# A change to a kernel

A Trainium2 kernel in Tile for eight cores. Each change is traced through the code before it is run; then its result is given, and at the end why.

## The inputs

From the reference program:

~~~python
kernel_name = 'mk_sandwich_d1_jaxref_r4_2019e7'
~~~

The reference program's inputs, by name, type and shape, before any split over the cores:

~~~text
L0_attn_x: bfloat16 [4, 1024, 512]
L0_attn_w_qkv: bfloat16 [1536, 512]
L0_attn_b_qkv: bfloat16 [1536]
L0_attn_w_out: bfloat16 [512, 512]
L0_attn_b_out: bfloat16 [512]
L0_ffn_router_weight: bfloat16 [8, 512]
L0_ffn_gate_up_proj: bfloat16 [8, 704, 512]
L0_ffn_down_proj: bfloat16 [8, 512, 352]
L0_ffn_sh_gate_w: bfloat16 [1408, 512]
L0_ffn_sh_up_w: bfloat16 [1408, 512]
L0_ffn_sh_down_w: bfloat16 [512, 1408]
L0_ffn_shared_gate_w: bfloat16 [1, 512]
~~~

## The kernel

This version passes the check below. Parts that the changes do not touch are left out, as marked.

~~~python
import math
import ml_dtypes
import numpy as np
from concourse import bass, mybir
from concourse.libnrt import PhysicalAddress, get_dma_mask_from_physical, logical_to_physical_core_id
ALL = ("core_a", "core_b", "hbm")
BF = mybir.dt.bfloat16
HF = mybir.dt.float16
F32 = mybir.dt.float32
U32 = mybir.dt.uint32
I32 = mybir.dt.int32
ACT = mybir.ActivationFunctionType
ALU = mybir.AluOpType
AX = mybir.AxisListType
RG = [list(range(8))]
EPS = 1e-5
NT = 15
ROW = 514
FAR = 1 << 20
def input_shard_spec():
    return {
        "L0_attn_x": (("core_a", "core_b"), "hbm", None),
        "L0_ffn_gate_up_proj": (ALL, None, None),
        "L0_ffn_down_proj": (ALL, None, None),
        "L0_ffn_sh_gate_w": (ALL, None),
        "L0_ffn_sh_up_w": (ALL, None),
        "L0_ffn_sh_down_w": (ALL, None),
    }
def _consts():
# ... lines 30 to 35 left out
    mask = np.zeros((128, 4, 4, 128))
# ... lines 37 to 50 left out
    ones_h = np.ones((128, 128), hf)
    hfc = np.concatenate(
        [ident_h, qdec.reshape(128, 512).astype(hf), upper, ones_h, mask.reshape(128, 2048).astype(hf)], axis=1
    )
    bfc = np.eye(128).astype(ml_dtypes.bfloat16)
    odd = np.zeros((128, 8))
    odd[:, 1::2] = 1.0
    iota8 = np.tile(np.arange(8.0), (128, 1))
    e = np.arange(8)
    tri = np.tile(((e[None, :] < e[:, None]) * 1.0).reshape(1, 64), (128, 1))
    thr = np.tile(np.arange(4) * 128.0, (128, 1))
    jv = np.tile(np.arange(16.0), (128, 1))
    fc = np.concatenate([lamn.reshape(128, 512), kdec, odd, iota8, tri, thr, jv], axis=1).astype(np.float32)
    pair = (np.arange(2)[None, :, None] * 512 + np.arange(4)[None, None, :] * 128 + np.arange(128)[:, None, None])
    pair = pair.reshape(128, 8).astype(np.uint32)
    init = np.zeros((128, ROW // 2), np.uint32)
    init[:, ROW // 2 - 1] = FAR
    return hfc, bfc, fc, pair, init
def kernel(tc, ins, outs):
    nc = tc.nc
    PE = mybir.EngineType.PE
# ... lines 72 to 79 left out
    hS = nc.dram_tensor("hS", [NT * 128, ROW], HF)
    yD = nc.dram_tensor("yD", [1024, 512], BF)
# ... lines 82 to 85 left out
    ):
        att_cm = tc.sbuf_pool(name="att", bufs=1)
        att = att_cm.__enter__()
        pid = nc.vector.partition_id()
        def psum(shape, dt, name):
            return ps.tile(shape, dt, tag="ps", name=name)
        def psum2(shape, dt, name):
            return ps.tile(shape, dt, tag="sc", name=name)
        order = tc.manual_schedule()
        order.__enter__()
        xs = per.tile([128, 4, 512], BF, name="xs")
        xv = x[:, :, :].rearrange("a (t p) h -> p (a t) h", p=128)
        nc.sync.dma_start(out=xs[:, 0:2], in_=xv[:, 0:2])
        nc.sync.dma_start(out=xs[:, 2:4], in_=xv[:, 2:4])
        hfc = per.tile([128, 2944], HF, name="hfc_s")
        nc.sync.dma_start(out=hfc[:, 0:128], in_=hfc_d[:, 0:128])
        b12 = att.tile([12, 128], BF, name="b12")
        nc.scalar.dma_start(out=b12[:], in_=ins["L0_attn_b_qkv"][:].rearrange("(a b) -> a b", a=12))
        bfc = per.tile([128, 128], BF, name="bfc_s")
        nc.scalar.dma_start(out=bfc[:], in_=bfc_d[:, :])
        wqkv = per.tile([128, 4, 1536], BF, tag="wqkv", name="wqkv")
# ... lines 107 to 109 left out
        vbias = att.tile([128, 512], BF, name="vbias")
        nc.sync.dma_start(out=vbias[:], in_=ins["L0_attn_b_qkv"][1024:1536].unsqueeze(0).broadcast_to([128, 512]))
        fc = per.tile([128, 512 + 16 + 8 + 8 + 64 + 4 + 16], F32, name="fc_s")
        nc.sync.dma_start(out=fc[:], in_=fc_d[:, :])
        nc.sync.dma_start(out=hfc[:, 128:2944], in_=hfc_d[:, 128:2944])
        m_gu = att.tile([128, 4, 2, 176], BF, name="m_gu")
        nc.sync.dma_start_transpose(out=m_gu[:, :, 0, :], in_=ins["L0_ffn_sh_gate_w"][:, :])
        nc.sync.dma_start_transpose(out=m_gu[:, :, 1, :], in_=ins["L0_ffn_sh_up_w"][:, :])
        m_egu = att.tile([128, 4, 704], BF, name="m_egu")
        nc.sync.dma_start_transpose(out=m_egu[:], in_=ins["L0_ffn_gate_up_proj"][0, :, :])
        m_sd = per.tile([128, 11, 64], BF, name="m_sd")
        nc.sync.dma_start_transpose(out=m_sd[:], in_=ins["L0_ffn_sh_down_w"][:, :])
        wout = att.tile([128, 4, 512], BF, name="wout")
        nc.sync.dma_start_transpose(out=wout[:], in_=ins["L0_attn_w_out"][:, :])
        ednat = att.tile([128, 4, 352], BF, name="ednat")
# ... lines 125 to 127 left out
        rwn = att.tile([9, 512], BF, name="rwn")
        nc.sync.dma_start(out=rwn[0:8, :], in_=ins["L0_ffn_router_weight"][:, :])
        nc.sync.dma_start(out=rwn[8:9, :], in_=ins["L0_ffn_shared_gate_w"][:, :])
        obias = att.tile([1, 512], BF, name="obias")
        nc.sync.dma_start(out=obias[:], in_=ins["L0_attn_b_out"][:].rearrange("(a b) -> a b", a=1))
        pairt = per.tile([128, 8], U32, name="pairt")
        nc.sync.dma_start(out=pairt[:], in_=pair_d[:, :])
        initt = att.tile([128, ROW // 2], U32, name="initt")
        nc.sync.dma_start(out=initt[:], in_=init_d[:, :])
        ident = hfc[:, 0:128]
        qdec = hfc[:, 128:640].rearrange("p (g c) -> p g c", g=4)
        upper = hfc[:, 640:768]
        ones_h = hfc[:, 768:896]
        mask = hfc[:, 896:2944].rearrange("p (a b) -> p a b", a=4)
# ... lines 142 to 145 left out
        tri = fc[:, 544:608].rearrange("p (a b) -> p a b", a=8)
        thr = fc[:, 608:612]
        jv = fc[:, 612:628]
        neghalf = per.tile([128, 4], F32, name="neghalf")
        nc.gpsimd.memset(neghalf[:], -0.5)
        ones = per.tile([1, 128], BF, name="ones")
        nc.gpsimd.memset(ones[:], 1.0)
        bd = att.tile([128, 4, 4, 128], HF, name="bd")
        nc.gpsimd.memset(bd[:], 0.0)
        sloc = att.tile([128, 5, 128], F32, name="sloc")
        nc.gpsimd.memset(sloc[:, 0, :], 0.0)
        nc.scalar.activation(neghalf[:, 3:4], neghalf[:, 0:1], ACT.Copy)
        warm = psum([128, 512], F32, "warm")
        for _ in range(10):
            nc.tensor.matmul(warm[:], bd[:, 0, 0, :], bd[:, 0].rearrange("p g f -> p (g f)"), start=True, stop=True)
        a_gu = per.tile([128, 8, 8, 176], BF, name="a_gu")
        a_egu = per.tile([128, 8, 4, 704], BF, name="a_egu")
        a_ed = per.tile([128, 8, 3, 512], BF, name="a_ed")
        a_st = per.tile([128, 8, 128], HF, name="a_st")
        m_ed = att.tile([128, 3, 512], BF, name="m_ed")
        m_st = per.tile([128, 128], HF, name="m_st")
        def rstd_of(var, rstd, k):
            ve = wk.tile([128, k], F32, tag=f"ve{k}", name="ve")
            nc.vector.tensor_scalar_add(ve[:], var, EPS)
            nc.gpsimd.tensor_tensor(out=rstd, in0=ve[:], in1=neghalf[:, 0:k], op=ALU.pow)
        def stats(src, mv):
            st = wk.tile([128, 6], F32, tag="st", name="st", bufs=4)
            nc.vector.bn_stats(out=st[:], in_=src)
            nc.vector.bn_aggr(out=mv, in_=st[:])
        u = per.tile([128, 4, 512], F32, name="u")
        sh2 = per.tile([128, 4], F32, name="sh2")
        hT = per.tile([128, 4, 512], HF, name="hT")
        rw_s = per.tile([128, 4, 16], BF, name="rw_s")
        sig = per.tile([128, 4], F32, name="sig")
        w12 = per.tile([128, 2, 4], F32, name="w12")
        posu = per.tile([128, 2, 4], U32, name="posu")
        ej = per.tile([1, 16], I32, name="ej")
        if True:
            zk = att.tile([128, 2 * 4 * ROW], HF, tag="zk", name="zk")
            zT = zk[:, 0:2048].rearrange("p (a b) -> p a b", a=4)
            kd = zk[:, 2048:4096].rearrange("p (a b) -> p a b", a=4)
            mv1 = att.tile([128, 4, 2], F32, name="mv1")
            rs1 = att.tile([128, 4], F32, name="rs1")
            zs = []
            def znorm(t):
                z = wk.tile([128, 512], HF, tag="z", name="z", bufs=4)
                nc.vector.tensor_scalar(
                    out=z[:], in0=xs[:, t, :], scalar1=mv1[:, t, 0:1], scalar2=rs1[:, t : t + 1],
                    op0=ALU.subtract, op1=ALU.mult,
                )
                zs.append(z)
# ... lines 197 to 210 left out
            sems = cc.sems
            def bcast(k, dst, src, pattern, cc=cc, sems=sems):
                inc = cc.remote_dma_broadcast_einops(dst, src, remote_sem=sems[k], repeat=pattern)
                cc.wait_inc(sems[k], inc, acquire=[dst])
            bt = psum2([128, 12], BF, "bt")
            nc.tensor.transpose(bt[:], b12[:], bfc[0:12, 0:12])
            bcol = att.tile([128, 12], F32, name="bcol")
            nc.scalar.copy(bcol[:], bt[:])
            for t in range(4):
                tp = psum([128, 4, 128], HF, "tp")
                for hc in range(4):
                    nc.tensor.transpose(tp[:, hc, :], zs[t][:, hc * 128 : hc * 128 + 128], ident)
                nc.scalar.copy(zT[:, :, t * 128 : t * 128 + 128], tp[:])
            qT = att.tile([128, 4, 512], HF, name="qT")
            qdT = att.tile([128, 4, 512], HF, name="qdT")
            kT = att.tile([128, 4, 512], HF, name="kT")
            vv = att.tile([128, 4, 512], HF, name="vv")
            for g in range(4):
                pk = psum2([128, 512], F32, "pk")
                for hc in range(4):
                    nc.tensor.matmul(
                        pk[:], wqkv[:, hc, 512 + g * 128 : 640 + g * 128], zT[:, hc, :], start=hc == 0, stop=hc == 3
                    )
                nc.scalar.activation(kT[:, g, :], pk[:], ACT.Identity, bias=bcol[:, 4 + g : 5 + g])
            def vproj(t):
                pv = psum([128, 512], F32, "pv")
                for hc in range(4):
                    nc.tensor.matmul(
                        pv[:], zT[:, hc, t * 128 : t * 128 + 128], wqkv[:, hc, 1024:1536], start=hc == 0, stop=hc == 3
                    )
                nc.vector.tensor_tensor(out=vv[:, t, :], in0=pv[:], in1=vbias[:], op=ALU.add)
            def kdecay(n):
                tk = psum2([128, 16, 32], HF, "tk")
                for g in range(4):
                    nc.tensor.transpose(
                        tk[:, 4 * g : 4 * g + 4, :].rearrange("p a b -> p (a b)"), kT[:, g, n * 128 : n * 128 + 128], ident
                    )
                nc.vector.tensor_tensor(
                    out=kd[:, n, :].rearrange("p (h d) -> p h d", h=16),
                    in0=tk[:],
                    in1=kdec.unsqueeze(2).broadcast_to([128, 16, 32]),
                    op=ALU.mult,
                )
            def qproj(g):
                pq = psum([128, 512], F32, "pq")
                for hc in range(4):
                    nc.tensor.matmul(
                        pq[:], wqkv[:, hc, g * 128 : g * 128 + 128], zT[:, hc, :], start=hc == 0, stop=hc == 3
                    )
                nc.scalar.activation(qT[:, g, :], pq[:], ACT.Identity, bias=bcol[:, g : g + 1])
            def qdecay(g):
                nc.vector.tensor_tensor(
                    out=qdT[:, g, :].rearrange("p (n c) -> p n c", n=4),
                    in0=qT[:, g, :].rearrange("p (n c) -> p n c", n=4),
                    in1=qdec[:, g : g + 1, :].broadcast_to([128, 4, 128]),
                    op=ALU.mult,
                )
# ... lines 268 to 283 left out
            for n in range(1, 4):
                tmp = wk.tile([128, 128], F32, tag="stmp", name="stmp")
# ... lines 286 to 290 left out
            par = att.tile([128, 1], F32, name="par")
# ... lines 292 to 298 left out
            mvo = att.tile([128, 4, 2], F32, name="mvo")
            r2 = att.tile([128, 4], F32, name="r2")
            mvu = att.tile([128, 4, 2], F32, name="mvu")
            r3 = att.tile([128, 4], F32, name="r3")
            sTms, oaccs, aTs, pos_ = {}, {}, {}, {}
            def scores(n):
                cs = slice(n * 128, n * 128 + 128)
                sTm = sTms[n] = att.tile([128, 4, 512], HF, tag="sTm", name="sTm", bufs=2)
                sc = [psum2([128, 4, 128], F32, f"sc{j}") for j in range(4)]
                for j in range(4):
                    rw = slice(32 * j, 32 * j + 32)
                    for g in range(4):
                        nc.tensor.matmul(sc[j][:, g, :], kT[rw, g, cs], qT[rw, g, cs], start=True, stop=True)
                for j in range(4):
                    src = sc[j][:].rearrange("p g c -> p (g c)")
                    if j:
                        raw = att.tile([128, 512], HF, tag="raw", name="raw", bufs=2)
                        nc.scalar.copy(raw[:], src)
                        nc.vector.tensor_tensor(out=sTm[:, j, :], in0=raw[:], in1=mask[:, j, :], op=ALU.mult)
                    else:
                        nc.vector.tensor_tensor(out=sTm[:, j, :], in0=src, in1=mask[:, j, :], op=ALU.mult)
            def intra(n):
                oacc = oaccs[n] = psum([128, 4, 128], F32, "oacc")
                for j in range(4):
                    for g in range(4):
                        h = 4 * g + j
                        nc.tensor.matmul(
                            oacc[32 * j : 32 * j + 32, g, :],
                            vv[:, n, h * 32 : h * 32 + 32],
                            sTms[n][:, j, g * 128 : g * 128 + 128],
                            start=g == 0, stop=False, skip_group_check=True,
                        )
            def states():
                carry = att.tile([128, 4, 128], F32, name="carry")
                nc.vector.scalar_tensor_tensor(
                    out=carry[:],
                    in0=a_st[:, bass.ds(pid & 6, 1), :].broadcast_to([128, 4, 128]),
                    scalar=par[:],
                    in1=lamn.rearrange("p (n f) -> p n f", n=4),
                    op0=ALU.mult, op1=ALU.mult,
                )
                nc.vector.tensor_add(carry[:], carry[:], sloc[:, 0:4])
                for j in range(4):
                    rw = slice(32 * j, 32 * j + 32)
                    dst = bd[rw].rearrange("p n g f -> p (n g) f")[:, :, 32 * j : 32 * j + 32]
                    src = carry[rw].rearrange("p n (g d) -> p (n g) d", g=4)
                    if j % 2:
                        nc.vector.tensor_copy(dst, src)
                    else:
                        nc.scalar.copy(dst, src)
            def inter(n):
                cs = slice(n * 128, n * 128 + 128)
                for g in range(4):
                    nc.tensor.matmul(
                        oaccs[n][:, g, :], bd[:, n, g, :], qdT[:, g, cs], start=False, stop=g == 3, skip_group_check=True
                    )
                aT = aTs[n] = att.tile([128, 4, 128], HF, tag="aT", name="aT", bufs=2)
                nc.scalar.copy(aT[:], oaccs[n][:])
            def proj(t):
                po = pos_[t] = psum([128, 512], F32, "po")
                nc.tensor.matmul(po[:], ones[:], obias[:], start=True, stop=False)
                for g in range(4):
                    nc.tensor.matmul(po[:], aTs[t][:, g, :], wout[:, g, :], start=False, stop=g == 3)
                stats(po[:], mvo[:, t, :])
                rstd_of(mvo[:, t, 1:2], r2[:, t : t + 1], 1)
            def resid(t):
                nc.vector.scalar_tensor_tensor(
                    out=u[:, t, :], in0=pos_[t][:], scalar=r2[:, t : t + 1], in1=xs[:, t, :], op0=ALU.mult, op1=ALU.add
                )
                stats(u[:, t, :], mvu[:, t, :])
                rstd_of(mvu[:, t, 1:2], r3[:, t : t + 1], 1)
            nms = {}
            def norm(t):
                nm = wk.tile([128, 1], F32, tag="nm", name="nm")
                nc.vector.scalar_tensor_tensor(
                    out=nm[:], in0=mvu[:, t, 0:1], scalar=-1.0, in1=r3[:, t : t + 1], op0=ALU.mult, op1=ALU.mult
                )
                nc.scalar.activation(
                    hrow[:, 0, t, 0:512], u[:, t, :], ACT.Identity, bias=nm[:], scale=r3[:, t : t + 1]
                )
                nc.vector.scalar_tensor_tensor(
                    out=sh2[:, t : t + 1], in0=mvo[:, t, 0:1], scalar=-1.0, in1=r2[:, t : t + 1],
                    op0=ALU.mult, op1=ALU.mult,
                )
                nc.gpsimd.tensor_copy(hrow[:, 1, t, 0:512], hrow[:, 0, t, 0:512])
            def htrans(t):
                tp2 = psum([128, 4, 128], HF, "tp2")
                for hc in range(4):
                    nc.tensor.transpose(tp2[:, hc, :], hrow[:, 0, t, hc * 128 : hc * 128 + 128], ident)
                nc.scalar.copy(hT[:, :, t * 128 : t * 128 + 128], tp2[:])
            gv = a_gu[:].rearrange("p a r k -> p a (r k)")
            acts = []
            def shared_gu(half, lo, hi):
                if not acts:
                    acts.append(per.tile([128, 11, 512], BF, tag="wqkv", name="act"))
                act = acts[0]
                ts = slice(half * 256, half * 256 + 256)
                for b in range(lo, hi):
                    bs = slice(b * 128, b * 128 + 128)
                    pg = psum2([128, 256], F32, "pg")
                    pu = psum2([128, 256], F32, "pu")
                    for hc in range(4):
                        nc.tensor.matmul(pg[:], gv[:, 2 * hc, bs], hT[:, hc, ts], start=hc == 0, stop=hc == 3)
                    for hc in range(4):
                        nc.tensor.matmul(pu[:], gv[:, 2 * hc + 1, bs], hT[:, hc, ts], start=hc == 0, stop=hc == 3)
                    sg = wk.tile([128, 256], BF, tag="sg", name="sg", bufs=2)
                    nc.scalar.activation(sg[:], pg[:], ACT.Silu)
                    nc.vector.tensor_mul(act[:, b, ts], pu[:], sg[:])
            def own_down():
                for b, lo in enumerate((0, 128, 224)):
                    td = psum([128, 4, 128], BF, "td")
                    for a in range(4):
                        nc.tensor.transpose(td[:, a, :], ednat[:, a, lo : lo + 128], bfc[:])
                    nc.scalar.copy(m_ed[:, b, :], td[:].rearrange("p a b -> p (a b)"))
                nc.gpsimd.memset(m_ed[0:32, 2, :], 0.0)
                rT = psum([128, 4, 16], BF, "rT")
                for hc in range(4):
                    nc.tensor.transpose(rT[:, hc, 0:9], rwn[:, hc * 128 : hc * 128 + 128], bfc[0:9, 0:9])
                nc.scalar.copy(rw_s[:, :, 0:9], rT[:, :, 0:9])
            hrow_t = att.tile([128, 2 * 4 * ROW], HF, tag="zk", name="hrow")
            hrow = hrow_t[:].rearrange("p (k t r) -> p k t r", k=2, t=4)
            nc.gpsimd.tensor_copy(
                hrow.rearrange("p k t r -> p (k t) r")[:, :, 512:514].bitcast(U32), pairt[:].unsqueeze(2)
            )
            scores(0)
            own_down()
            scores(1)
            intra(0)
            states()
            nc.scalar.dma_start(
                out=hS[:, :].rearrange("(j p) r -> p j r", p=128),
                in_=initt[:].bitcast(HF).unsqueeze(1).broadcast_to([128, NT, ROW]),
            )
            scores(2)
            inter(0)
            intra(1)
            proj(0)
            inter(1)
            bcast(2, a_egu[:], m_egu[:], "R p a k -> S p R a k")
            bcast(3, a_ed[:], m_ed[:], "R p a k -> S p R a k")
            scores(3)
            resid(0)
            intra(2)
# ... lines 442 to 447 left out
            inter(3)
            norm(1)
            htrans(0)
            resid(2)
            proj(3)
            htrans(1)
            shared_gu(0, 0, 1)
            norm(2)
            resid(3)
            shared_gu(0, 1, 2)
            htrans(2)
            norm(3)
            shared_gu(0, 2, 4)
            htrans(3)
            order.__exit__(None, None, None)
            lg = psum([128, 4, 16], F32, "lg")
            for t in range(4):
                for hc in range(4):
                    nc.tensor.matmul(
                        lg[:, t, 0:9], hT[:, hc, t * 128 : t * 128 + 128], rw_s[:, hc, 0:9], start=hc == 0, stop=hc == 3
                    )
            ls = att.tile([128, 4, 16], F32, name="ls")
            nc.vector.tensor_copy(ls[:, :, 0:9], lg[:, :, 0:9])
            mx = att.tile([128, 4, 8], F32, name="mx")
            mi = att.tile([128, 4, 8], U32, name="mi")
# ... lines 473 to 475 left out
            mif = att.tile([128, 2, 4], F32, name="mif")
            nc.vector.tensor_copy(mif[:], mi[:, :, 0:2].rearrange("p t k -> p k t"))
            oh = att.tile([128, 2, 4, 8], F32, name="oh")
            nc.vector.tensor_tensor(
                out=oh[:].rearrange("p k t e -> p (k t) e"),
                in0=iota8.unsqueeze(1).broadcast_to([128, 8, 8]),
                in1=mif[:].rearrange("p k t -> p (k t)").unsqueeze(2).broadcast_to([128, 8, 8]),
                op=ALU.is_equal,
            )
            ms = att.tile([128, 4, 8], HF, name="ms")
            nc.vector.tensor_add(ms[:], oh[:, 0], oh[:, 1])
            shared_gu(0, 4, 8)
            rk = psum([128, 8, 8], F32, "rk")
            rkv = rk[:].rearrange("p a b -> p (a b)")
            msv = ms[:].rearrange("p a b -> p (a b)")
            nc.tensor.matmul(rkv[:, 0:32], upper, msv, start=True, stop=False, skip_group_check=True)
            for s in range(1, 4):
                nc.tensor.matmul(
                    rkv[:, 8 * s : 32], ones_h, msv[:, 0 : 32 - 8 * s], start=False, stop=s == 3, skip_group_check=True
                )
            tt = psum([128, 8], F32, "tt")
            for t in range(4):
                nc.tensor.matmul(tt[:], ones_h, ms[:, t, :], start=t == 0, stop=t == 3)
            cmp_ = att.tile([128, 8, 4], F32, name="cmp_")
            nc.vector.tensor_tensor(
                out=cmp_[:], in0=tt[:].unsqueeze(2).broadcast_to([128, 8, 4]),
                in1=thr.unsqueeze(1).broadcast_to([128, 8, 4]), op=ALU.is_gt,
            )
            ntl = att.tile([128, 8], F32, name="ntl")
            nc.vector.tensor_reduce(out=ntl[:], in_=cmp_[:], axis=AX.X, op=ALU.add)
            cs_ = att.tile([128, 8, 8], F32, name="cs_")
            nc.vector.tensor_tensor(out=cs_[:], in0=tri, in1=ntl[:].unsqueeze(1).broadcast_to([128, 8, 8]), op=ALU.mult)
            base = att.tile([128, 8], F32, name="base")
            nc.vector.tensor_reduce(out=base[:], in_=cs_[:], axis=AX.X, op=ALU.add)
            b128 = att.tile([128, 8], F32, name="b128")
            nc.vector.tensor_scalar_mul(b128[:], base[:], 128.0)
            slot = att.tile([128, 4, 8], F32, name="slot")
            nc.vector.tensor_tensor(
                out=slot[:], in0=rk[:, 0:4, :], in1=b128[:].unsqueeze(1).broadcast_to([128, 4, 8]), op=ALU.add
            )
            prod = att.tile([128, 2, 4, 8], F32, name="prod")
            for k in range(2):
                nc.vector.tensor_mul(prod[:, k], oh[:, k], slot[:])
            posf = att.tile([128, 8], F32, name="posf")
            nc.vector.tensor_reduce(
                out=posf[:], in_=prod[:].rearrange("p k t e -> p (k t) e"), axis=AX.X, op=ALU.add
            )
            nc.vector.tensor_copy(posu[:].rearrange("p k t -> p (k t)"), posf[:])
            scat = []
            for t in range(4):
                for k in range(2):
                    i = nc.gpsimd.indirect_dma_start(
                        out=hS[:, :],
                        out_offset=bass.IndirectOffsetOnAxis(ap=posu[:, k, t : t + 1], axis=0),
                        in_=hrow[:, k, t, :],
                        in_offset=None,
                    )
                    for p in scat:
                        tc.declare_no_dep(i.ins, p.ins, reason="slots are unique")
                    scat.append(i)
            shared_gu(0, 8, 11)
            ende = att.tile([1, 8], F32, name="ende")
            nc.vector.tensor_add(ende[:], base[0:1], ntl[0:1])
            ecmp = att.tile([1, 16, 8], F32, name="ecmp")
            nc.vector.tensor_tensor(
                out=ecmp[:], in0=ende[:].unsqueeze(1).broadcast_to([1, 16, 8]),
                in1=jv[0:1].unsqueeze(2).broadcast_to([1, 16, 8]), op=ALU.is_le,
            )
            ejf = att.tile([1, 16], F32, name="ejf")
            nc.vector.tensor_reduce(out=ejf[:], in_=ecmp[:], axis=AX.X, op=ALU.add)
            nc.vector.tensor_scalar_min(ej[:], ejf[:], 7.0)
            dm = att.tile([128, 4], F32, name="dm")
            nc.vector.tensor_sub(dm[:], mx[:, :, 0], mx[:, :, 1])
            th = att.tile([128, 8], F32, name="th")
            nc.scalar.activation(th[:, 0:4], dm[:], ACT.Tanh, scale=0.5)
            nc.scalar.activation(th[:, 4:8], ls[:, :, 8], ACT.Tanh, scale=0.5)
            nc.vector.tensor_scalar(out=w12[:, 0], in0=th[:, 0:4], scalar1=0.5, scalar2=0.5, op0=ALU.mult, op1=ALU.add)
            nc.vector.tensor_scalar(out=w12[:, 1], in0=th[:, 0:4], scalar1=-0.5, scalar2=0.5, op0=ALU.mult, op1=ALU.add)
            nc.vector.tensor_scalar(out=sig[:], in0=th[:, 4:8], scalar1=0.5, scalar2=0.5, op0=ALU.mult, op1=ALU.add)
            shared_gu(1, 0, 11)
        cc_cm.__exit__(None, None, None)
        att_cm.__exit__(None, None, None)
        ffn_cm = tc.sbuf_pool(name="ffn", bufs=1, reuse_waits="tile")
        ffn = ffn_cm.__enter__()
        a_sd = ffn.tile([128, 11, 8, 64], BF, name="a_sd")
        with tc.collective(replica_groups=RG, shared_outs=[a_sd[:]], sems=1) as cc:
            bcast(0, a_sd[:], m_sd[:], "R p a k -> S p a R k", cc, cc.sems)
            act = acts[0]
            dg = ffn.tile([128, 2, 4, 128], HF, name="dg")
            for k in range(2):
                for t in range(4):
                    nc.vector.tensor_scalar_mul(dg[:, k, t, :], ident, w12[:, k, t : t + 1])
            X = ffn.tile([128, NT, ROW], HF, name="X")
            hv = hS[:, :].rearrange("(j p) r -> p j r", p=128)
            for lo, hi in ((0, 2), (2, 5), (5, 10), (10, 15)):
                nc.sync.dma_start(out=X[:, lo:hi, :], in_=hv[:, lo:hi, :])
            _, evals = nc.values_load_multi_w_load_instructions(
                ej[0:1, 0:NT], engines=[PE], min_val=0, max_val=7,
                skip_runtime_bounds_check_because="ej counts experts and is clamped to 7",
            )
            XTs, pys = {}, {}
            def xtrans(j):
                xp = psum([128, 4, 128], HF, "xp")
                for hc in range(4):
                    nc.tensor.transpose(xp[:, hc, :], X[:, j, hc * 128 : hc * 128 + 128], ident)
                XT = XTs[j] = ffn.tile([128, 4, 128], HF, tag="XT", name="XT", bufs=3)
                nc.vector.tensor_copy(XT[:], xp[:])
            ats = {}
            def gate_up(j):
                e = evals[j]
                eg = psum2([128, 352], F32, "eg")
                eu = psum2([128, 352], F32, "eu")
                for hc in range(4):
                    nc.tensor.matmul(
                        eg[:], XTs[j][:, hc, :], a_egu[:, bass.ds(e, 1), hc, 0:352], start=hc == 0, stop=hc == 3
                    )
                for hc in range(4):
                    nc.tensor.matmul(
                        eu[:], XTs[j][:, hc, :], a_egu[:, bass.ds(e, 1), hc, 352:704], start=hc == 0, stop=hc == 3
                    )
                es = ffn.tile([128, 352], BF, tag="es", name="es", bufs=3)
                nc.scalar.activation(es[:], eg[:], ACT.Silu)
                at = ats[j] = ffn.tile([128, 352], BF, tag="at", name="at", bufs=3)
                nc.vector.tensor_mul(at[:], eu[:], es[:])
            yscat, aT2s = [], {}
            def atrans(j):
                ap_ = psum([128, 3, 128], BF, "ap_")
                for b, lo in enumerate((0, 128, 224)):
                    nc.tensor.transpose(ap_[:, b, :], ats[j][:, lo : lo + 128], bfc[:])
                aT2 = aT2s[j] = ffn.tile([128, 3, 128], BF, tag="aT2", name="aT2", bufs=3)
                nc.vector.tensor_copy(aT2[:], ap_[:])
            def down(j):
                e = evals[j]
                py = psum([128, 512], F32, "py")
                for b in range(3):
                    nc.tensor.matmul(py[:], aT2s[j][:, b, :], a_ed[:, bass.ds(e, 1), b, :], start=b == 0, stop=b == 2)
                ys = ffn.tile([128, 512], BF, tag="ys", name="ys", bufs=4)
                nc.scalar.copy(ys[:], py[:])
                i = nc.gpsimd.indirect_dma_start(
                    out=yD[:, :],
                    out_offset=bass.IndirectOffsetOnAxis(ap=X[:, j, 512:514].bitcast(U32), axis=0),
                    in_=ys[:],
                    in_offset=None,
                    bounds_check=1023,
                    oob_is_err=False,
                )
                for p in yscat:
                    tc.declare_no_dep(i.ins, p.ins, reason="pair rows are unique")
                yscat.append(i)
            xtrans(0)
            xtrans(1)
            for j in range(NT):
                gate_up(j)
                if j >= 1:
                    atrans(j - 1)
                if j + 2 < NT:
                    xtrans(j + 2)
                if j >= 2:
                    down(j - 2)
            atrans(NT - 1)
            down(NT - 2)
        a_out = a_egu[:].rearrange("p a b c -> p (a b c)")[:, 0:16384].rearrange("p (t r h) -> p t r h", t=4, r=8)
        with tc.collective(replica_groups=RG, shared_outs=[a_out], sems=4) as cc:
            sems = cc.sems
            Y = ffn.tile([128, 2, 4, 512], BF, name="Y")
            yv = yD[:, :].rearrange("(k t p) h -> p k t h", k=2, p=128)
            shs = {}
            def shared_down(t):
                pd = psum2([128, 512], F32, "pd")
                for b in range(11):
                    nc.tensor.matmul(
                        pd[:], act[:, b, t * 128 : t * 128 + 128], a_sd[:, b].rearrange("p r k -> p (r k)"),
                        start=b == 0, stop=b == 10,
                    )
                s_ = shs[t] = ffn.tile([128, 512], BF, tag="shs", name="s_", bufs=4)
                nc.scalar.activation(s_[:], pd[:], ACT.Identity, scale=sig[:, t : t + 1])
            ov = out[:, :, :].rearrange("b (s t p) h -> t p (b s) h", s=2, p=128)
            pfs, yos = {}, {}
            mv4 = ffn.tile([128, 4, 2], F32, name="mv4")
            r4 = ffn.tile([128, 4], F32, name="r4")
            def combine(t):
                pf = pfs[t] = psum([128, 512], F32, "pf")
                nc.tensor.matmul(pf[:], bfc[:], shs[t][:], start=True, stop=False)
                for k in range(2):
                    nc.tensor.matmul(pf[:], dg[:, k, t, :], Y[:, k, t, :], start=False, stop=k == 1)
                stats(pf[:], mv4[:, t, :])
                rstd_of(mv4[:, t, 1:2], r4[:, t : t + 1], 1)
            def emit(t):
                nb = wk.tile([128, 1], F32, tag="nm", name="nb")
                nc.vector.scalar_tensor_tensor(
                    out=nb[:], in0=mv4[:, t, 0:1], scalar=-1.0, in1=r4[:, t : t + 1], op0=ALU.mult, op1=ALU.mult
                )
                nc.vector.tensor_add(nb[:], nb[:], sh2[:, t : t + 1])
                fn = ffn.tile([128, 512], F32, tag="fn", name="fn", bufs=2)
                nc.scalar.activation(fn[:], pfs[t][:], ACT.Identity, bias=nb[:], scale=r4[:, t : t + 1])
                yo = wk.tile([128, 512], BF, tag="z", name="yo", bufs=4)
                nc.vector.tensor_add(yo[:], fn[:], u[:, t, :])
                for arm in tc.SwitchCoreId([mybir.EngineType.Pool, mybir.EngineType.SP]):
                    rank = arm.logical % 8
                    chip = [
                        logical_to_physical_core_id(arm.logical - rank + r, arm.node_id_4, trn_type="TRN2")
                        for r in range(8)
                    ]
                    pa = PhysicalAddress.from_phys(chip[0], node_id=arm.node_id_4)
                    cc.remote_dma(
                        a_out[:, t, rank], yo[:], remote_sem=sems[t], pid=pa.pnc, routing_id=pa.rid,
                        dma_engine_mask=get_dma_mask_from_physical(chip[rank], chip[0]),
                    )
                    if rank == 0:
                        inc = sum(get_dma_mask_from_physical(c, chip[0]).bit_count() for c in chip)
                        cc.wait_inc(sems[t], inc, acquire=[a_out[:, t]])
                        nc.sync.dma_start(out=ov[t], in_=a_out[:, t])
            shared_down(0)
            down(NT - 1)
            for t in range(4):
                nc.sync.dma_start(out=Y[:, :, t, :], in_=yv[:, :, t, :])
            shared_down(1)
            shared_down(2)
            combine(0)
            shared_down(3)
            combine(1)
            emit(0)
            combine(2)
            emit(1)
            combine(3)
            emit(2)
            emit(3)
        ffn_cm.__exit__(None, None, None)
~~~

## The check

Each version is built for the chip and then run in the instruction-level simulator with its race detector on. The run must end, and the outputs must be finite and agree with the reference within bounds. A version can fail by a data race, a semaphore race, a deadlock, NaN or inf, wrong values, a read of memory that it has not written, or a refusal by the build. The simulator fills memory that was never written with NaN and refuses most reads of bytes that still belong to an earlier tile. Tile gives a tile its slot at its first write; tiles of one tag take their slots in the order in which the code first writes them, while other ready work may be reordered; a deadlock over slots is found when the kernel is built. The race detector takes semaphore waits and drains, with what follows from them, as order. Queue order serves between TensorE's matmuls and transposes, except in the row-tile case below; on another engine it does not order a compute instruction's write after an earlier compute instruction's read, whatever the distance. It also counts as data races, when nothing orders them, two engines on one PSUM bank and 32-partition quadrant, reads included; two matmuls from different row tiles of one tiling mode into one bank and quadrant; and two Pool instructions in which different Q7 cores both read or both write the same 16 partitions, the cores being counted from each operand's start partition. A wait on an engine's compute instruction covers its earlier compute instructions. Most reads of SBUF or PSUM bytes last written under another tensor's name are refused, padding included.

## Change 1, to the kernel above

~~~diff
--- before.py
+++ after.py
@@ -57,9 +57,9 @@
     odd[:, 1::2] = 1.0
     iota8 = np.tile(np.arange(8.0), (128, 1))
     e = np.arange(8)
-    tri = np.tile(((e[None, :] < e[:, None]) * 1.0).reshape(1, 64), (128, 1))
+    tri = np.tile(((e[None, :] < e[:, None]) * 128.0).reshape(1, 64), (128, 1))
     thr = np.tile(np.arange(4) * 128.0, (128, 1))
-    jv = np.tile(np.arange(16.0), (128, 1))
+    jv = np.tile(np.arange(16.0) * 128.0, (128, 1))
     fc = np.concatenate([lamn.reshape(128, 512), kdec, odd, iota8, tri, thr, jv], axis=1).astype(np.float32)
     pair = (np.arange(2)[None, :, None] * 512 + np.arange(4)[None, None, :] * 128 + np.arange(128)[:, None, None])
     pair = pair.reshape(128, 8).astype(np.uint32)
@@ -95,7 +95,8 @@
         order.__enter__()
         xs = per.tile([128, 4, 512], BF, name="xs")
         xv = x[:, :, :].rearrange("a (t p) h -> p (a t) h", p=128)
-        nc.sync.dma_start(out=xs[:, 0:2], in_=xv[:, 0:2])
+        nc.sync.dma_start(out=xs[:, 0:1], in_=xv[:, 0:1])
+        nc.scalar.dma_start(out=xs[:, 1:2], in_=xv[:, 1:2])
         nc.sync.dma_start(out=xs[:, 2:4], in_=xv[:, 2:4])
         hfc = per.tile([128, 2944], HF, name="hfc_s")
         nc.sync.dma_start(out=hfc[:, 0:128], in_=hfc_d[:, 0:128])
@@ -154,7 +155,7 @@
         nc.gpsimd.memset(bd[:], 0.0)
         sloc = att.tile([128, 5, 128], F32, name="sloc")
         nc.gpsimd.memset(sloc[:, 0, :], 0.0)
-        nc.scalar.activation(neghalf[:, 3:4], neghalf[:, 0:1], ACT.Copy)
+        nc.scalar.activation(sloc[:, 4, 0:1], sloc[:, 0, 0:1], ACT.Silu)
         warm = psum([128, 512], F32, "warm")
         for _ in range(10):
             nc.tensor.matmul(warm[:], bd[:, 0, 0, :], bd[:, 0].rearrange("p g f -> p (g f)"), start=True, stop=True)
@@ -220,7 +221,10 @@
                 tp = psum([128, 4, 128], HF, "tp")
                 for hc in range(4):
                     nc.tensor.transpose(tp[:, hc, :], zs[t][:, hc * 128 : hc * 128 + 128], ident)
-                nc.scalar.copy(zT[:, :, t * 128 : t * 128 + 128], tp[:])
+                if t < 3:
+                    nc.scalar.copy(zT[:, :, t * 128 : t * 128 + 128], tp[:])
+                else:
+                    nc.vector.tensor_copy(zT[:, :, t * 128 : t * 128 + 128], tp[:])
             qT = att.tile([128, 4, 512], HF, name="qT")
             qdT = att.tile([128, 4, 512], HF, name="qdT")
             kT = att.tile([128, 4, 512], HF, name="kT")
@@ -304,22 +308,23 @@
             def scores(n):
                 cs = slice(n * 128, n * 128 + 128)
                 sTm = sTms[n] = att.tile([128, 4, 512], HF, tag="sTm", name="sTm", bufs=2)
-                sc = [psum2([128, 4, 128], F32, f"sc{j}") for j in range(4)]
-                for j in range(4):
+                sc = {j: psum2([128, 4, 128], F32, f"sc{j}") for j in (3, 1, 0, 2)}
+                for j in (3, 1, 0, 2):
                     rw = slice(32 * j, 32 * j + 32)
                     for g in range(4):
                         nc.tensor.matmul(sc[j][:, g, :], kT[rw, g, cs], qT[rw, g, cs], start=True, stop=True)
-                for j in range(4):
+                for j in (3, 1, 0, 2):
                     src = sc[j][:].rearrange("p g c -> p (g c)")
                     if j:
                         raw = att.tile([128, 512], HF, tag="raw", name="raw", bufs=2)
                         nc.scalar.copy(raw[:], src)
-                        nc.vector.tensor_tensor(out=sTm[:, j, :], in0=raw[:], in1=mask[:, j, :], op=ALU.mult)
+                        eng = nc.gpsimd if j == 3 else nc.vector
+                        eng.tensor_tensor(out=sTm[:, j, :], in0=raw[:], in1=mask[:, j, :], op=ALU.mult)
                     else:
                         nc.vector.tensor_tensor(out=sTm[:, j, :], in0=src, in1=mask[:, j, :], op=ALU.mult)
             def intra(n):
                 oacc = oaccs[n] = psum([128, 4, 128], F32, "oacc")
-                for j in range(4):
+                for j in (0, 1, 2, 3):
                     for g in range(4):
                         h = 4 * g + j
                         nc.tensor.matmul(
@@ -337,12 +342,13 @@
                     in1=lamn.rearrange("p (n f) -> p n f", n=4),
                     op0=ALU.mult, op1=ALU.mult,
                 )
-                nc.vector.tensor_add(carry[:], carry[:], sloc[:, 0:4])
+                tot = att.tile([128, 4, 128], HF, name="tot")
+                nc.vector.tensor_add(tot[:], carry[:], sloc[:, 0:4])
                 for j in range(4):
                     rw = slice(32 * j, 32 * j + 32)
                     dst = bd[rw].rearrange("p n g f -> p (n g) f")[:, :, 32 * j : 32 * j + 32]
-                    src = carry[rw].rearrange("p n (g d) -> p (n g) d", g=4)
-                    if j % 2:
+                    src = tot[rw].rearrange("p n (g d) -> p (n g) d", g=4)
+                    if j < 3:
                         nc.vector.tensor_copy(dst, src)
                     else:
                         nc.scalar.copy(dst, src)
@@ -421,21 +427,19 @@
                 hrow.rearrange("p k t r -> p (k t) r")[:, :, 512:514].bitcast(U32), pairt[:].unsqueeze(2)
             )
             scores(0)
-            own_down()
             scores(1)
             intra(0)
             states()
+            scores(2)
             nc.scalar.dma_start(
                 out=hS[:, :].rearrange("(j p) r -> p j r", p=128),
                 in_=initt[:].bitcast(HF).unsqueeze(1).broadcast_to([128, NT, ROW]),
             )
-            scores(2)
             inter(0)
             intra(1)
             proj(0)
             inter(1)
             bcast(2, a_egu[:], m_egu[:], "R p a k -> S p R a k")
-            bcast(3, a_ed[:], m_ed[:], "R p a k -> S p R a k")
             scores(3)
             resid(0)
             intra(2)
@@ -448,6 +452,8 @@
             inter(3)
             norm(1)
             htrans(0)
+            own_down()
+            bcast(3, a_ed[:], m_ed[:], "R p a k -> S p R a k")
             resid(2)
             proj(3)
             htrans(1)
@@ -457,9 +463,8 @@
             shared_gu(0, 1, 2)
             htrans(2)
             norm(3)
-            shared_gu(0, 2, 4)
+            shared_gu(0, 2, 3)
             htrans(3)
-            order.__exit__(None, None, None)
             lg = psum([128, 4, 16], F32, "lg")
             for t in range(4):
                 for hc in range(4):
@@ -484,18 +489,18 @@
             )
             ms = att.tile([128, 4, 8], HF, name="ms")
             nc.vector.tensor_add(ms[:], oh[:, 0], oh[:, 1])
-            shared_gu(0, 4, 8)
+            shared_gu(0, 3, 5)
             rk = psum([128, 8, 8], F32, "rk")
             rkv = rk[:].rearrange("p a b -> p (a b)")
             msv = ms[:].rearrange("p a b -> p (a b)")
+            tt = psum([128, 8], F32, "tt")
+            for t in range(4):
+                nc.tensor.matmul(tt[:], ones_h, ms[:, t, :], start=t == 0, stop=t == 3)
             nc.tensor.matmul(rkv[:, 0:32], upper, msv, start=True, stop=False, skip_group_check=True)
             for s in range(1, 4):
                 nc.tensor.matmul(
                     rkv[:, 8 * s : 32], ones_h, msv[:, 0 : 32 - 8 * s], start=False, stop=s == 3, skip_group_check=True
                 )
-            tt = psum([128, 8], F32, "tt")
-            for t in range(4):
-                nc.tensor.matmul(tt[:], ones_h, ms[:, t, :], start=t == 0, stop=t == 3)
             cmp_ = att.tile([128, 8, 4], F32, name="cmp_")
             nc.vector.tensor_tensor(
                 out=cmp_[:], in0=tt[:].unsqueeze(2).broadcast_to([128, 8, 4]),
@@ -507,20 +512,23 @@
             nc.vector.tensor_tensor(out=cs_[:], in0=tri, in1=ntl[:].unsqueeze(1).broadcast_to([128, 8, 8]), op=ALU.mult)
             base = att.tile([128, 8], F32, name="base")
             nc.vector.tensor_reduce(out=base[:], in_=cs_[:], axis=AX.X, op=ALU.add)
-            b128 = att.tile([128, 8], F32, name="b128")
-            nc.vector.tensor_scalar_mul(b128[:], base[:], 128.0)
             slot = att.tile([128, 4, 8], F32, name="slot")
             nc.vector.tensor_tensor(
-                out=slot[:], in0=rk[:, 0:4, :], in1=b128[:].unsqueeze(1).broadcast_to([128, 4, 8]), op=ALU.add
+                out=slot[:], in0=rk[:, 0:4, :], in1=base[:].unsqueeze(1).broadcast_to([128, 4, 8]), op=ALU.add
             )
             prod = att.tile([128, 2, 4, 8], F32, name="prod")
-            for k in range(2):
-                nc.vector.tensor_mul(prod[:, k], oh[:, k], slot[:])
+            nc.vector.tensor_tensor(
+                out=prod[:].rearrange("p k t e -> p k (t e)"),
+                in0=oh[:].rearrange("p k t e -> p k (t e)"),
+                in1=slot[:].rearrange("p t e -> p (t e)").unsqueeze(1).broadcast_to([128, 2, 32]),
+                op=ALU.mult,
+            )
             posf = att.tile([128, 8], F32, name="posf")
             nc.vector.tensor_reduce(
                 out=posf[:], in_=prod[:].rearrange("p k t e -> p (k t) e"), axis=AX.X, op=ALU.add
             )
             nc.vector.tensor_copy(posu[:].rearrange("p k t -> p (k t)"), posf[:])
+            order.__exit__(None, None, None)
             scat = []
             for t in range(4):
                 for k in range(2):
@@ -533,9 +541,11 @@
                     for p in scat:
                         tc.declare_no_dep(i.ins, p.ins, reason="slots are unique")
                     scat.append(i)
-            shared_gu(0, 8, 11)
+            shared_gu(0, 5, 8)
             ende = att.tile([1, 8], F32, name="ende")
-            nc.vector.tensor_add(ende[:], base[0:1], ntl[0:1])
+            nc.vector.scalar_tensor_tensor(
+                out=ende[:], in0=ntl[0:1], scalar=128.0, in1=base[0:1], op0=ALU.mult, op1=ALU.add
+            )
             ecmp = att.tile([1, 16, 8], F32, name="ecmp")
             nc.vector.tensor_tensor(
                 out=ecmp[:], in0=ende[:].unsqueeze(1).broadcast_to([1, 16, 8]),
@@ -552,34 +562,30 @@
             nc.vector.tensor_scalar(out=w12[:, 0], in0=th[:, 0:4], scalar1=0.5, scalar2=0.5, op0=ALU.mult, op1=ALU.add)
             nc.vector.tensor_scalar(out=w12[:, 1], in0=th[:, 0:4], scalar1=-0.5, scalar2=0.5, op0=ALU.mult, op1=ALU.add)
             nc.vector.tensor_scalar(out=sig[:], in0=th[:, 4:8], scalar1=0.5, scalar2=0.5, op0=ALU.mult, op1=ALU.add)
-            shared_gu(1, 0, 11)
+            shared_gu(1, 0, 9)
         cc_cm.__exit__(None, None, None)
         att_cm.__exit__(None, None, None)
         ffn_cm = tc.sbuf_pool(name="ffn", bufs=1, reuse_waits="tile")
         ffn = ffn_cm.__enter__()
         a_sd = ffn.tile([128, 11, 8, 64], BF, name="a_sd")
-        with tc.collective(replica_groups=RG, shared_outs=[a_sd[:]], sems=1) as cc:
-            bcast(0, a_sd[:], m_sd[:], "R p a k -> S p a R k", cc, cc.sems)
+        if True:
             act = acts[0]
             dg = ffn.tile([128, 2, 4, 128], HF, name="dg")
             for k in range(2):
                 for t in range(4):
                     nc.vector.tensor_scalar_mul(dg[:, k, t, :], ident, w12[:, k, t : t + 1])
-            X = ffn.tile([128, NT, ROW], HF, name="X")
-            hv = hS[:, :].rearrange("(j p) r -> p j r", p=128)
-            for lo, hi in ((0, 2), (2, 5), (5, 10), (10, 15)):
-                nc.sync.dma_start(out=X[:, lo:hi, :], in_=hv[:, lo:hi, :])
+            XT = ffn.tile([128, 4, NT * 128], HF, name="XT")
+            ids = ffn.tile([128, NT, 2], HF, name="ids")
+            tick = ffn.tile([1, 4], HF, name="tick")
+            for q, (lo, hi) in enumerate(((0, 256), (256, 640), (640, 1280), (1280, 1920))):
+                nc.sync.dma_start_transpose(out=XT[:, :, lo:hi], in_=hS[lo:hi, 0:512])
+                nc.vector.tensor_copy(tick[:, q : q + 1], XT[0:1, 0, lo : lo + 1])
+                if q == 0:
+                    nc.scalar.dma_start(out=ids[:], in_=hS[:, 512:514].rearrange("(j p) r -> p j r", p=128))
             _, evals = nc.values_load_multi_w_load_instructions(
                 ej[0:1, 0:NT], engines=[PE], min_val=0, max_val=7,
                 skip_runtime_bounds_check_because="ej counts experts and is clamped to 7",
             )
-            XTs, pys = {}, {}
-            def xtrans(j):
-                xp = psum([128, 4, 128], HF, "xp")
-                for hc in range(4):
-                    nc.tensor.transpose(xp[:, hc, :], X[:, j, hc * 128 : hc * 128 + 128], ident)
-                XT = XTs[j] = ffn.tile([128, 4, 128], HF, tag="XT", name="XT", bufs=3)
-                nc.vector.tensor_copy(XT[:], xp[:])
             ats = {}
             def gate_up(j):
                 e = evals[j]
@@ -587,11 +593,11 @@
                 eu = psum2([128, 352], F32, "eu")
                 for hc in range(4):
                     nc.tensor.matmul(
-                        eg[:], XTs[j][:, hc, :], a_egu[:, bass.ds(e, 1), hc, 0:352], start=hc == 0, stop=hc == 3
-                    )
-                for hc in range(4):
-                    nc.tensor.matmul(
-                        eu[:], XTs[j][:, hc, :], a_egu[:, bass.ds(e, 1), hc, 352:704], start=hc == 0, stop=hc == 3
+                        eg[:], XT[:, hc, j * 128 : j * 128 + 128], a_egu[:, bass.ds(e, 1), hc, 0:352], start=hc == 0, stop=hc == 3
+                    )
+                for hc in range(4):
+                    nc.tensor.matmul(
+                        eu[:], XT[:, hc, j * 128 : j * 128 + 128], a_egu[:, bass.ds(e, 1), hc, 352:704], start=hc == 0, stop=hc == 3
                     )
                 es = ffn.tile([128, 352], BF, tag="es", name="es", bufs=3)
                 nc.scalar.activation(es[:], eg[:], ACT.Silu)
@@ -613,7 +619,7 @@
                 nc.scalar.copy(ys[:], py[:])
                 i = nc.gpsimd.indirect_dma_start(
                     out=yD[:, :],
-                    out_offset=bass.IndirectOffsetOnAxis(ap=X[:, j, 512:514].bitcast(U32), axis=0),
+                    out_offset=bass.IndirectOffsetOnAxis(ap=ids[:, j, :].bitcast(U32), axis=0),
                     in_=ys[:],
                     in_offset=None,
                     bounds_check=1023,
@@ -622,14 +628,15 @@
                 for p in yscat:
                     tc.declare_no_dep(i.ins, p.ins, reason="pair rows are unique")
                 yscat.append(i)
-            xtrans(0)
-            xtrans(1)
             for j in range(NT):
                 gate_up(j)
+                if j == 0:
+                    cc2 = tc.collective(replica_groups=RG, shared_outs=[a_sd[:], tick[:]], sems=1)
+                    cc = cc2.__enter__()
+                    bcast(0, a_sd[:], m_sd[:], "R p a k -> S p a R k", cc, cc.sems)
+                    cc2.__exit__(None, None, None)
                 if j >= 1:
                     atrans(j - 1)
-                if j + 2 < NT:
-                    xtrans(j + 2)
                 if j >= 2:
                     down(j - 2)
             atrans(NT - 1)
@@ -668,36 +675,40 @@
                 nc.vector.tensor_add(nb[:], nb[:], sh2[:, t : t + 1])
                 fn = ffn.tile([128, 512], F32, tag="fn", name="fn", bufs=2)
                 nc.scalar.activation(fn[:], pfs[t][:], ACT.Identity, bias=nb[:], scale=r4[:, t : t + 1])
-                yo = wk.tile([128, 512], BF, tag="z", name="yo", bufs=4)
-                nc.vector.tensor_add(yo[:], fn[:], u[:, t, :])
+                nc.vector.tensor_add(a_out[:, t, 0], fn[:], u[:, t, :])
                 for arm in tc.SwitchCoreId([mybir.EngineType.Pool, mybir.EngineType.SP]):
                     rank = arm.logical % 8
                     chip = [
                         logical_to_physical_core_id(arm.logical - rank + r, arm.node_id_4, trn_type="TRN2")
                         for r in range(8)
                     ]
-                    pa = PhysicalAddress.from_phys(chip[0], node_id=arm.node_id_4)
-                    cc.remote_dma(
-                        a_out[:, t, rank], yo[:], remote_sem=sems[t], pid=pa.pnc, routing_id=pa.rid,
-                        dma_engine_mask=get_dma_mask_from_physical(chip[rank], chip[0]),
-                    )
-                    if rank == 0:
-                        inc = sum(get_dma_mask_from_physical(c, chip[0]).bit_count() for c in chip)
-                        cc.wait_inc(sems[t], inc, acquire=[a_out[:, t]])
+                    if rank:
+                        pa = PhysicalAddress.from_phys(chip[0], node_id=arm.node_id_4)
+                        cc.remote_dma(
+                            a_out[:, t, rank], a_out[:, t, 0], remote_sem=sems[t], pid=pa.pnc, routing_id=pa.rid,
+                            dma_engine_mask=get_dma_mask_from_physical(chip[rank], chip[0]),
+                        )
+                    else:
+                        if t == 0:
+                            cc.wait_entry_barrier(synchronizes=[a_out[:, :, 1:8]])
+                        inc = sum(get_dma_mask_from_physical(c, chip[0]).bit_count() for c in chip[1:])
+                        cc.wait_inc(sems[t], inc, acquire=[a_out[:, t, 1:8]])
                         nc.sync.dma_start(out=ov[t], in_=a_out[:, t])
-            shared_down(0)
             down(NT - 1)
             for t in range(4):
                 nc.sync.dma_start(out=Y[:, :, t, :], in_=yv[:, :, t, :])
-            shared_down(1)
-            shared_down(2)
-            combine(0)
-            shared_down(3)
-            combine(1)
-            emit(0)
-            combine(2)
-            emit(1)
-            combine(3)
-            emit(2)
-            emit(3)
+            with tc.manual_schedule(engines={PE, mybir.EngineType.Activation, mybir.EngineType.DVE}):
+                shared_gu(1, 9, 11)
+                shared_down(0)
+                shared_down(1)
+                combine(0)
+                shared_down(2)
+                combine(1)
+                emit(0)
+                shared_down(3)
+                combine(2)
+                emit(1)
+                combine(3)
+                emit(2)
+                emit(3)
         ffn_cm.__exit__(None, None, None)
~~~

### Trace

1. Hunks, in the diff's order.
 - `_consts`: `tri` and `jv` are scaled by 128.
 - `xs` block 1 moves to a scalar-queue DMA.
 - The warm-up activation now reads `sloc[:, 0, 0:1]`, writes `sloc[:, 4, 0:1]` and uses Silu.
 - The `zT` copy for t=3 goes to the Vector engine.
 - `scores`: order (3,1,0,2) over tag `sc`; the j=3 mask multiply goes to GpSimd (`raw`, `sTm`).
 - `intra`: the loop is rewritten with the same order.
 - `states`: new `tot` in half precision; three block copies on Vector, one on Scalar.
 - `own_down`, `bcast(3, ...)` and the `hS` fill move later.
 - `shared_gu` ranges change, and `order.__exit__` moves past `posu`.
 - `tt` is written before `rk`; `b128` is removed; `prod` becomes one instruction; `ende` is scaled.
 - `X` and `xtrans` are replaced by DMA transposes into `XT`, plus `ids` and `tick`; the `a_sd` collective moves into the j loop.
 - `emit` writes `a_out[:, t, 0]`; rank 0 no longer sends to itself; the tail gets a manual schedule.

2. Constants. Does every user of `tri` and `jv` follow the scale? `base` becomes 128 times the count of earlier tiles, which is what `b128` held, so `slot` is unchanged. `ende = ntl*128 + base`, compared with `jv = 128*j`, gives the same truth values. With `ntl` = 2 and `base` = 256, `ende` is 512, which is ≤ 128*j from j=4 on, as 4 ≤ j was. The values are small and exact in fp32.

3. Early loads and warm-up. `xs[:, 0:1]`, `xs[:, 1:2]` and `xs[:, 2:4]` cover all four blocks. `sloc[:, 0, :]` is written by the memset two lines before the activation reads it. The users of `sloc[:, 4]` are in lines left out; `states` reads only `sloc[:, 0:4]`. `neghalf` is still fully set by its memset.

4. `scores`. Could two row tiles share a bank? Each `sc[j]` is 4*128*4 = 2048 bytes, one whole bank, and each j has its own tile, so they do not. The new GpSimd multiply reads `raw` and `mask` and writes `sTm`, all in SBUF; the PSUM read stays on `nc.scalar.copy(raw[:], src)`. `raw` has two slots: j=3 and j=1 take them, and j=2 waits for the Vector multiply of j=1 or the GpSimd multiply of j=3. That multiply depends only on j=3's copy and earlier Pool work, so no cycle appears there.

5. `states`. `tot` is written over [128,4,128] before each `tot[rw]` read. Source and destination of each copy start in the same quadrant. `tot` adds 1024 bytes per partition to `att`; the pool total cannot be formed from the printed lines.

6. Does the later `own_down` starve a reader? `rw_s` is first read by the `lg` matmuls, after it. `a_ed` is first read in `down`, after the collective closes. Its three `td` tiles and `rT` are each released by the Scalar copy that follows. `po` of t=2 may be live then, but its reader `resid(2)` is Vector work that does not depend on `own_down`. The exact slot count is in lines left out.

7. Routing. `tt` and `rk` are separate PSUM tiles, each complete before its read. `prod` multiplies `oh` as [128,2,32] by `slot` flattened to 32 and repeated twice; element (k, t, e) meets slot (t, e), as the k loop did.

8. `shared_gu`. Are all eleven blocks of both halves still written? The earlier calls for half 0 were (0,1), (1,2), (2,4), (4,8), (8,11), covering blocks 0 to 10. The new calls are `shared_gu(0, 0, 1)`, `shared_gu(0, 1, 2)`, `shared_gu(0, 2, 3)`, `shared_gu(0, 3, 5)` and `shared_gu(0, 5, 8)`: blocks 0, 1, 2, 3–4, 5–7. Half 1 has `shared_gu(1, 0, 9)` and, at the tail, `shared_gu(1, 9, 11)`: blocks 0 to 10. For half 0 no printed call names blocks 8, 9 and 10.

9. Could an unseen line supply them? The left-out lines before `inter(3)` are unchanged and come ahead of `htrans(0)`, the first writer of `hT`, and the earlier ranges already tiled 0 to 11 without any help. The hunk offsets after `shared_gu(0, 5, 8)` agree with no other insertion: +8 before that hunk, +10 after it, explained by the three-line `ende` replacing one line. So `act[:, 8:11, 0:256]` has no writer.

10. Is that region read? `shared_down(t)` runs `for b in range(11)` with `act[:, b, t * 128 : t * 128 + 128]`. At t=0, b=8 it reads `act[:, 8, 0:128]`; t=0 and t=1 together read all of columns 0 to 255 for b = 8, 9, 10. At t=2 and t=3 the columns lie in half 1 and are written.

11. What do those bytes hold? `act` is `per.tile([128, 11, 512], BF, tag="wqkv", name="act")`, sharing a tag with `wqkv` [128,4,1536]. `wqkv` has 12288 bytes per partition and `act` 11264. Block 8 starts at byte 8*1024 = 8192, so the three blocks lie in bytes 8192 to 11263. If the tag has one slot, these were last written under `wqkv`; with another slot they were never written. Either way the matmul operand is bytes that `act` did not write, and the check refuses that read. A dependency on the writers of blocks 0 to 7 does not fill them.

12. The `XT` path, briefly. Four transposes cover columns 0–256, 256–640, 640–1280 and 1280–1920, all of 15*128, in a 2-byte dtype into SBUF from the SP queue. The Trainium skill says two transposing streams in flight corrupt each other; here all are issued from SP. It also warns of transposes beside remote writes; `tick` copies read each `XT` piece, and `tick` is in the later collective's `shared_outs`, tying that collective to the transposes. `ids` supplies the offsets that `X[:, j, 512:514]` held.

13. The output path. `a_out[:, t, 0]` is written locally on every core, and rank 0 receives only slots 1 to 7, with `inc` summed over `chip[1:]` to match. `wait_entry_barrier` behaviour is not shown; no fault is visible in the counts.

14. Weighing. The missing half-0 blocks are certain on every schedule and on all cores, and `shared_down(0)` meets them before any output is made. The builder's view of `tick` and of the barrier call is only a possible earlier refusal. The forecast is that the simulator stops at the first matmul in `shared_down(0)` with b=8, as a read of memory not written under `act`. Wrong values would follow only if that read were let through.

Verdict before the run: it reads memory that it has not written, or goes out of bounds (chance of passing: 3 in 100).

### Result

The version read memory that it had not written, or went out of bounds.

~~~text
concourse.bass_interp.WorkerFailure: Worker process crashed during simulation: 2 (exit code 1), 3 (exit code 1), 4 (exit code 1), 5 (exit code 1)
Worker 2 raised RuntimeError: Attempt to read data for sbuf tensor act_780 (id: 105) accessed memory that's potentially conflicting with
- wqkv_120 (line 107, id: 10)
(The other workers' errors are in this exception's `raised`, and on stderr.)
~~~

## Trying a fix

Steps 8 to 11 found this: worker 2's conflict between `act_780` (id 105) and `wqkv_120` (line 107, id 10) is `act[:, 8:11, 0:256]`, which no call writes. `shared_gu(0, 5, 8)`, standing where `shared_gu(0, 8, 11)` stood, must run to 11.

~~~diff
--- before.py
+++ after.py
@@ -542,5 +542,5 @@
                         tc.declare_no_dep(i.ins, p.ins, reason="slots are unique")
                     scat.append(i)
-            shared_gu(0, 5, 8)
+            shared_gu(0, 5, 11)
             ende = att.tile([1, 8], F32, name="ende")
             nc.vector.scalar_tensor_tensor(
~~~

Half 0 now has blocks 0, 1, 2, 3–4 and 5–10, half 1 has 0–8 and 9–10, so `shared_down` reads only written bytes. The three added blocks use the same `sc` and `sg` slots, outside the manual schedule, where the earlier kernel computed blocks 8 to 10. What remains is a fault that the stop hid: a race around `tick`, the transposes or the entry barrier of `a_out`. A pass is the likelier outcome. Chance of passing: 85 in 100.

The patched version passed the check.

The run confirms that blocks 8 to 10 of half 0 were the missing writes, and that no second fault stops the build or the simulation; the patched version was not run on a chip. The patch cures the fault: one call gets a longer range and no other order is added. It gives up nothing of the change. With this call the printed ranges meet up to 11 in both halves, so no second place needs mending.

## Why change 1 failed

The deciding rule is the check's: most reads of bytes last written under another tensor's name are refused, and that of a matmul operand is among them. Before the change, the half-0 calls ran without a gap from 0 to 11, ending in `shared_gu(0, 8, 11)`, and half 1 was the one call `shared_gu(1, 0, 11)`, so every column that `shared_down` reads had been written as `act`. By the code a chip would be harmed too, since stale QKV weights would enter the down projection in place of activations, giving wrong values for the first 256 tokens of each core (not run).

The trace in hindsight. The forecast of the trace was right in kind. Steps 8 to 11 decided it, and the message settles step 11's open choice of slot in favour of the old `wqkv` bytes. It names no instruction, so step 14's place for the stop, the first b=8 matmul of `shared_down(0)`, is likely but not shown.

Step 9's offsets are right: the headers give 533 to 541, +8, at that hunk, and 552 to 562, +10, after it, and the two added lines are the `ende` edit. Such offsets say nothing about unseen unchanged lines, however; for those the support is step 9's other point, that the old printed ranges already covered 0 to 11.

Step 3 is false in "two lines before": the memset of `sloc[:, 0, :]` is the line directly before the activation. The conclusion stands.

Step 4 is false in "depends only on j=3's copy and earlier Pool work". That multiply is also the first write of `sTm`, whose tag has `bufs=2`, so in `scores(2)` and `scores(3)` it also waits for the matmuls of `intra(0)` and `intra(1)` that read the earlier tiles. Both calls stand ahead in the code, so no cycle follows.

Steps 3, 5 and 6 left points to omitted lines; step 13 left the barrier call open. The patched version keeps all of them and passes.

To carry over. When a change re-cuts the ranges of a producer called in several places, list every call for each part of the tile and compare the union with what the consumer reads, especially where the tile reuses another tensor's tag.
